# Moving the row-maxima stacking DMAs from the SP queue to the ScalarE queue, with their semaphore waits

A Trainium2 kernel in raw Bass, reviewed for correctness before it was run.

## The reference

~~~python
import numpy as np
import jax
import jax.numpy as jnp
def _softmax(x, axis=-1):
    return jax.nn.softmax(x, axis=axis)
def _gelu(x):
    return jax.nn.gelu(x, approximate=True)
def _silu(x):
    return jax.nn.silu(x)
def _sigmoid(x):
    return jax.nn.sigmoid(x)
def _layernorm(x, axis=-1, eps=1e-05):
    m = jnp.mean(x, axis=axis, keepdims=True)
    v = jnp.var(x, axis=axis, keepdims=True)
    return (x - m) / jnp.sqrt(v + eps)
def _scatter_add(tgt, idx, src, axis=0):
    return tgt.at[idx].add(src)
def _segment_sum(src, seg, n):
    return jax.ops.segment_sum(src, seg, n)
kernel_name = 'mk_seq_postln_d1_jaxref_r8_047b36'
def setup_inputs(seed: int=0):
    np.random.seed(seed)
    _w = jnp.asarray
    def _L0_attn_setup():
        import jax, jax.numpy as jnp
        import numpy as np
        B, T, C = (4, 256, 128)
        NH = 16
        HS = C // NH
        key = jax.random.key(seed)
        k1, k2, k3, k4, k5 = jax.random.split(key, 5)
        s_in = 1.0 / np.sqrt(C)
        x = jax.random.normal(k1, (B, T, C), dtype=jnp.float32)
        w_attn = jax.random.normal(k2, (C, 3 * C), dtype=jnp.float32) * s_in
        b_attn = jnp.zeros((3 * C,), dtype=jnp.float32)
        w_proj = jax.random.normal(k3, (C, C), dtype=jnp.float32) * s_in
        b_proj = jnp.zeros((C,), dtype=jnp.float32)
        return {'x': x, 'w_attn': w_attn, 'b_attn': b_attn, 'w_proj': w_proj, 'b_proj': b_proj}
    _L0_attn_in = _L0_attn_setup()
    def _L0_ffn_setup():
        import jax, jax.numpy as jnp
        import numpy as np
        DIM = 128
        def _reference_tuple_inner(x, W_r, W_k, W_v, mu_r, mu_k):
            B, T, C = x.shape
            x_prev = jnp.concatenate([jnp.zeros((B, 1, C), x.dtype), x[:, :-1, :]], axis=1)
            xr = mu_r * x + (1.0 - mu_r) * x_prev
            xk = mu_k * x + (1.0 - mu_k) * x_prev
            r = jax.nn.sigmoid(jnp.einsum('btc,dc->btd', xr, W_r))
            k = jnp.einsum('btc,dc->btd', xk, W_k)
            k_act = jnp.square(jax.nn.relu(k))
            out = r * jnp.einsum('btc,dc->btd', k_act, W_v)
            new_state = x[:, -1, :]
            return (out, new_state)
        key = jax.random.key(seed)
        ks = jax.random.split(key, 6)
        B, T, C = (8, 256, DIM)
        x = jax.random.normal(ks[0], (B, T, C), dtype=jnp.float32)
        s = 1.0 / np.sqrt(C)
        W_r = jax.random.uniform(ks[1], (C, C), jnp.float32, -s, s)
        W_k = jax.random.uniform(ks[2], (C, C), jnp.float32, -s, s)
        W_v = jax.random.uniform(ks[3], (C, C), jnp.float32, -s, s)
        mu_r = jax.random.uniform(ks[4], (C,), jnp.float32)
        mu_k = jax.random.uniform(ks[5], (C,), jnp.float32)
        return {'x': x, 'W_r': W_r, 'W_k': W_k, 'W_v': W_v, 'mu_r': mu_r, 'mu_k': mu_k}
    _L0_ffn_in = _L0_ffn_setup()
    _d = {'L0_attn_x': _L0_attn_in['x'], 'L0_attn_w_attn': _L0_attn_in['w_attn'], 'L0_attn_b_attn': _L0_attn_in['b_attn'], 'L0_attn_w_proj': _L0_attn_in['w_proj'], 'L0_attn_b_proj': _L0_attn_in['b_proj'], 'L0_ffn_W_r': _L0_ffn_in['W_r'], 'L0_ffn_W_k': _L0_ffn_in['W_k'], 'L0_ffn_W_v': _L0_ffn_in['W_v'], 'L0_ffn_mu_r': _L0_ffn_in['mu_r'], 'L0_ffn_mu_k': _L0_ffn_in['mu_k']}
    _x0 = _d['L0_attn_x']
    _d['L0_attn_x'] = jax.random.normal(jax.random.fold_in(jax.random.key(seed), 1), (8, 512, 128), dtype=_x0.dtype)
    del _x0
    return _d
def reference(L0_attn_x, L0_attn_w_attn, L0_attn_b_attn, L0_attn_w_proj, L0_attn_b_proj, L0_ffn_W_r, L0_ffn_W_k, L0_ffn_W_v, L0_ffn_mu_r, L0_ffn_mu_k):
    def _L0_attn_ref(x, w_attn, b_attn, w_proj, b_proj):
        import jax, jax.numpy as jnp
        import numpy as np
        B, T, C = (4, 256, 128)
        NH = 16
        HS = C // NH
        Bsz, Tlen, Cdim = x.shape
        qkv = x @ w_attn + b_attn
        q, k, v = jnp.split(qkv, 3, axis=2)
        def heads(t):
            return t.reshape(Bsz, Tlen, NH, HS).transpose(0, 2, 1, 3)
        q, k, v = (heads(q), heads(k), heads(v))
        scale = 1.0 / np.sqrt(HS).astype(np.float32)
        att = jnp.einsum('bhqd,bhkd->bhqk', q, k) * scale
        causal = jnp.tril(jnp.ones((Tlen, Tlen), dtype=bool))
        att = jnp.where(causal, att, -jnp.inf)
        att = jax.nn.softmax(att, axis=-1)
        y = jnp.einsum('bhqk,bhkd->bhqd', att, v)
        y = y.transpose(0, 2, 1, 3).reshape(Bsz, Tlen, Cdim)
        return y @ w_proj + b_proj
    def _L0_ffn_ref(x, W_r, W_k, W_v, mu_r, mu_k):
        import jax, jax.numpy as jnp
        import numpy as np
        DIM = 128
        def _reference_tuple_inner(x, W_r, W_k, W_v, mu_r, mu_k):
            B, T, C = x.shape
            x_prev = jnp.concatenate([jnp.zeros((B, 1, C), x.dtype), x[:, :-1, :]], axis=1)
            xr = mu_r * x + (1.0 - mu_r) * x_prev
            xk = mu_k * x + (1.0 - mu_k) * x_prev
            r = jax.nn.sigmoid(jnp.einsum('btc,dc->btd', xr, W_r))
            k = jnp.einsum('btc,dc->btd', xk, W_k)
            k_act = jnp.square(jax.nn.relu(k))
            out = r * jnp.einsum('btc,dc->btd', k_act, W_v)
            new_state = x[:, -1, :]
            return (out, new_state)
        return _reference_tuple_inner(x, W_r, W_k, W_v, mu_r, mu_k)[0]
    x = L0_attn_x
    x = _layernorm(x + _L0_attn_ref(x, L0_attn_w_attn, L0_attn_b_attn, L0_attn_w_proj, L0_attn_b_proj), axis=-1)
    x = _layernorm(x + _L0_ffn_ref(x, L0_ffn_W_r, L0_ffn_W_k, L0_ffn_W_v, L0_ffn_mu_r, L0_ffn_mu_k), axis=-1)
    return x
_drawn_inputs = setup_inputs
def setup_inputs(seed=0):
    import zlib
    import numpy as np
    out = dict(_drawn_inputs(seed))
    spreads = {'L0_attn_b_attn': (0.0, 0.1), 'L0_attn_b_proj': (0.0, 0.1)}
    factors = {'L0_ffn_W_r': 3.02, 'L0_ffn_mu_r': 6.064}
    for name, (base, spread) in spreads.items():
        noise = np.random.default_rng([zlib.crc32(name.encode()), seed]).standard_normal(out[name].shape)
        drawn = base * np.exp(spread * noise) if base else spread * noise
        out[name] = jnp.asarray(drawn.astype(out[name].dtype))
    for name, factor in factors.items():
        out[name] = (out[name] * factor).astype(out[name].dtype)
    return out
~~~

## The kernel before

This version passed the check below.

Parts that the change does not touch are left out, as marked.

~~~python
from contextlib import ExitStack
import concourse.bass as bass
from concourse import mybir
F32 = mybir.dt.float32
BF16 = mybir.dt.bfloat16
U32 = mybir.dt.uint32
ALU = mybir.AluOpType
ACT = mybir.ActivationFunctionType
P = 128
NB, T, C = 8, 512, 128
NH = 16
HD = C // NH
NT = T // P
HG = 4
SLOTS = NH // HG
SCALE = float(HD) ** -0.5
EPS = 1e-5
LOWEST = -3.4e38
MASKED = -1e30
Q_PARTS = (0, 0, 0, 1, 1, 2)
K_PARTS = (0, 1, 2, 0, 1, 0)
MAX_ROW = len(Q_PARTS) * HD
PAIRS = SLOTS // 2
VW = 32
PCOL = (0, 512, 1024, 896)
PW = 1280
EX_PAIR = ([(0, 1), (0, 3)], [(1, 0)], [(0, 0)], [(0, 2), (1, 2)], [(1, 1), (1, 3)])
MX_PAIR = ([(0, 2)], [(0, 3)], [(1, 3)], [(0, 0), (1, 0)], [(1, 2)], [(0, 1), (1, 1)])
EX_FILLS = [[(2 * p + h, t) for h, t in fill] for p in range(HG // 2) for fill in EX_PAIR]
MX_FILLS = [[(2 * p + h, t) for h, t in fill] for p in range(HG // 2) for fill in MX_PAIR]
EX_UNITS, MX_UNITS = len(EX_FILLS), len(MX_FILLS)
STEPS = MX_UNITS
NO_EX = (7, 8)
EX_AT = {step: u for u, step in enumerate(s for s in range(STEPS) if s not in NO_EX)}
PV_AT = {1: 0, 3: 1, 7: 2, 9: 3}
PE_AT = {"maxT0": 2, "xT": 4, "q": 7, "k": 10, "Y1": 12, "maxT1": 16, "ynT": 17, "proj": 20, "v": 23, "maxT2": 26,
         "x1T": 30, "Y0": 35, "kT": 38, "maxT3": 41, "r": 42, "kv": 44}
ACT_AT = {"maxT0": 2, "xT": 4, "q": 6, "sums1": 9, "k": 11, "q_mid": 12, "k_mid": 15, "maxT1": 16, "ynT": 16, "norm2":
          20, "norm2b": 23, "v": 25, "maxT2": 26, "share0": 31, "share1": 32, "sums0": 33, "share2": 36, "share3": 37,
          "kT": 38, "maxT3": 40, "r": 41}
DVE_AT = {"aggregates2": 0, "q": 10, "Y1": 11, "k": 12, "add1": 20, "stats1": 22, "stats1b": 22, "aggregates1": 23,
          "norm1b": 26, "norm1": 27, "Y0": 35, "gated": 44, "add2": 46, "stats2": 47, "stats2b": 47}
POOL_AT = {"deviations2": 0, "residual": 1, "q_low": 2, "k_low": 3, "deviations1": 6, "mix1": 7, "mix0": 9, "squares":
           9}
MX_BANKS = 3
EX_BANKS = 2
def head_of(g, h):
    return h * SLOTS + g
SHARED_ORDER = sorted(PE_AT, key=PE_AT.get)
HEAD_ORDER = "xT q k v wT bp maxT3".split()
TAIL_ORDER = ["Y1"]
SHARED_BANK = dict.fromkeys("maxT0 xT q Y1 maxT1 proj v maxT2 Y0 kT maxT3 kv wT".split(), 0) | \
    dict.fromkeys("k ynT x1T r bp".split(), 1)
def shared_uses():
# ... lines 55 to 58 left out
    for b in range(NB):
        for name in SHARED_ORDER:
            prev_missing = b == 0 and name in ("Y1", "ynT", "proj", "x1T", "kT", "r", "kv")
            next_missing = b == NB - 1 and name in ("xT", "q", "k", "v", "maxT3")
            if not (prev_missing or next_missing):
                n[SHARED_BANK[name]] += 1
# ... lines 65 to 69 left out
SHARED_USES = shared_uses()
LOOP_FROM, LOOP_TO = 2, 6
def shared_use(name, b):
    if isinstance(b, int):
        return SHARED_USES[b, name]
    first = SHARED_USES[LOOP_FROM, name]
    per = SHARED_USES[LOOP_FROM + 1, name] - first
    return (b - LOOP_FROM) * per + first
def wait(eng, sem, value):
    if not isinstance(value, int) or value > 0:
# ... lines 80 to 84 left out
def block_kernel(nc, x, w_attn, b_attn, w_proj, b_proj, W_r, W_k, W_v, mu_r, mu_k, out):
    with ExitStack() as ctx:
        def sb(name, shape, dt=F32):
            return ctx.enter_context(nc.sbuf_tensor(name, shape, dt))
        def sem(name):
            return ctx.enter_context(nc.semaphore(name))
# ... lines 91 to 116 left out
        k_rest = sb("k_rest", [P, T])
        q_st = [sb(f"q_st{i}", [P, NH, T], BF16) for i in range(2)]
        k_st = [sb(f"k_st{i}", [P, NH, T], BF16) for i in range(2)]
        vals = [sb(f"vals{i}", [P, NT, NH, VW]) for i in range(2)]
# ... lines 121 to 141 left out
        m_part = sb("m_part", [P, NT, 2, HG], BF16)
        m_rows = sb("m_rows", [2 * HG, T], BF16)
        probs = [sb(f"probs{i}", [P, HG, PW]) for i in range(2)]
        yT = sb("yT", [P, T])
        rden = sb("rden", [P, NT, HG, 2])
        def bank_of(name):
            return ctx.enter_context(nc.psum_tensor(name, [P, T], F32))
        mx_ps = [bank_of(f"mx_ps{i}") for i in range(MX_BANKS)]
        ex_ps = [bank_of(f"ex_ps{i}") for i in range(EX_BANKS)]
        pv_ps = bank_of("pv_ps")
        sh_ps = [bank_of(f"sh_ps{i}") for i in range(2)]
        w_in_loaded, w_loaded = sem("w_in_loaded"), sem("w_loaded")
        b_qk_loaded, vecs_loaded = sem("b_qk_loaded"), sem("vecs_loaded")
        xin_loaded = [sem(f"xin_loaded{i}") for i in range(2)]
        xres_loaded = [sem(f"xres_loaded{i}") for i in range(2)]
        consts_g = sem("consts_g")
        mask_ready = sem("mask_ready")
        consts_v = sem("consts_v")
        ones_stacked = [sem(f"ones_stacked{i}") for i in range(2)]
        q_stacked, k_stacked = sem("q_stacked"), sem("k_stacked")
        rows_stacked = sem("rows_stacked")
        mx_full, mx_read = sem("mx_full"), sem("mx_read")
        ex_full, exp_done = sem("ex_full"), sem("exp_done")
        m_hi, m_parts = sem("m_hi"), sem("m_parts")
        causal = sem("causal")
        pv_done, yT_done, rden_done = sem("pv_done"), sem("yT_done"), sem("rden_done")
        sh_full = [sem(f"sh_full{i}") for i in range(2)]
        sh_read = [sem(f"sh_read{i}") for i in range(2)]
        high = [sem("q_high"), sem("k_high")]
        mid = [sem("q_mid"), sem("k_mid")]
        low = [sem("q_low"), sem("k_low")]
        xres_ready = sem("xres_ready")
        bn = [sem("bn1"), sem("bn2")]
        mean_var = [sem("mean_var1"), sem("mean_var2")]
        var_ready = [sem("var_ready1"), sem("var_ready2")]
        rstd_ready = [sem("rstd_ready1"), sem("rstd_ready2")]
        neg_mean_ready, shift_ready = sem("neg_mean_ready"), sem("shift_ready")
        x1_done, o_done, h2_done = sem("x1_done"), sem("o_done"), sem("h2_done")
        key_shares, mixed = sem("key_shares"), sem("mixed")
        kact_done = sem("kact_done")
        stored = sem("stored")
        yn_half, ynT_half, proj_half = sem("yn_half"), sem("ynT_half"), sem("proj_half")
        ynT_copied, h1_half, x1T_half = sem("ynT_copied"), sem("h1_half"), sem("x1T_half")
        prev_half, mixed_half, kT_half = sem("prev_half"), sem("mixed_half"), sem("kT_half")
        relu_half = sem("relu_half")
        kact_half, r_half, gate_half = sem("kact_half"), sem("r_half"), sem("gate_half")
        kv_half, gated_half, h2_half = sem("kv_half"), sem("gated_half"), sem("h2_half")
        passed_v, passed_g, passed_s = sem("passed_v"), sem("passed_g"), sem("passed_s")
        x_d = x.rearrange("b (t p) c -> b p t c", p=P)
        out_d = out.rearrange("b (t p) c -> b p t c", p=P)
        Q_DMAS = 16 * (len(Q_PARTS) + 1)
        K_DMAS = 16 * len(K_PARTS)
        def fixed(b):
            return isinstance(b, int)
        def has_prev(b):
            return not fixed(b) or b >= 1
        def has_next(b):
            return not fixed(b) or b <= NB - 2
        def exists(b, g):
            return not fixed(b) or 0 <= SLOTS * b + g < NB * SLOTS
        def over_sequences(eng, body):
            for b in range(LOOP_FROM):
                body(b, b % 2)
            with eng.Fori(LOOP_FROM // 2, LOOP_TO // 2) as i:
                for par in range(2):
                    body(i * 2 + par, par)
            for b in range(LOOP_TO, NB):
                body(b, b % 2)
        def ex_bank(b, g, u):
            deep = fixed(b) and b == NB - 1 and g >= SLOTS - 2
            banks = ex_ps + mx_ps if deep else ex_ps
            before = EX_BANKS if deep and g == SLOTS - 2 and u < EX_BANKS else len(banks)
            return banks[u % len(banks)], before
        def wait_full(eng, name, b):
            i = SHARED_BANK[name]
            wait(eng, sh_full[i], shared_use(name, b))
            return sh_ps[i], sh_read[i]
        def wait_read(eng, name, b):
            wait(eng, sh_read[SHARED_BANK[name]], shared_use(name, b))
        ynT_ps = x1T_ps = kv_ps = [mx_ps[0], ex_ps[0]]
        proj_ps = kT_ps = [mx_ps[1], ex_ps[1]]
        r_ps = [mx_ps[2], pv_ps]
        HALF = T // 2
        half_tiles = lambda half: range(half * NT // 2, (half + 1) * NT // 2)
        half_cols = lambda half: slice(half * HALF, (half + 1) * HALF)
        in_bank = lambda t: slice(t * P % HALF, t * P % HALF + P)
        block = ctx.enter_context(nc.Block())
        @block.sync
        def _(sp):
            def stack(which, part, b, par):
                if part == 0:
                    wait_apart(sp, exp_done, (b - 1) * (SLOTS * EX_UNITS), passed_s)
                if which == 0 and part == 0:
                    sp.dma_start(q_st[par][MAX_ROW:MAX_ROW + 2, :, :], zero_b[:, :]).then_inc(q_stacked, 16)
                st, part_of, sem_of = ((q_st[par], q_part, q_stacked), (k_st[par], k_part, k_stacked))[which]
                wait(sp, (high, mid, low)[part][which], b + 1)
                for band, band_part in enumerate((Q_PARTS, K_PARTS)[which]):
                    if band_part == part:
                        sp.dma_start(st[band * HD:(band + 1) * HD, :, :], part_of[:, part, :]).then_inc(sem_of, 16)
            def stack_maxima(b, par, g, step_b, name):
                wait_read(sp, name, step_b)
                first = head_of(g, 0)
                sp.dma_start(q_st[par][MAX_ROW:MAX_ROW + 2, first::SLOTS, :],
                             m_rows[:, :]).then_inc(rows_stacked, 16)
            def store(b):
                wait(sp, o_done, b * NT + NT)
                sp.dma_start(out_d[b], o_sb[:, :, :]).then_inc(stored, 16)
            sp.dma_start(x_in[0][:, :, :], x_d[0]).then_inc(xin_loaded[0], 16)
            sp.dma_start(w_in[:, :], w_attn).then_inc(w_in_loaded, 16)
            sp.dma_start(b_q[:, :], b_attn[0:C].rearrange("(h d a) -> d h a", d=HD, a=1),
                         allow_slow_non_contiguous=True).then_inc(b_qk_loaded, 16)
            sp.dma_start(b_k[:, :], b_attn[C:2 * C].rearrange("(h d a) -> d h a", d=HD, a=1),
                         allow_slow_non_contiguous=True).then_inc(b_qk_loaded, 16)
            for w, wd in enumerate((W_r, W_k, W_v)):
                sp.dma_start(w_ffn[:, w, :], wd).then_inc(w_loaded, 16)
            sp.dma_start(w_o[:, :], w_proj).then_inc(w_loaded, 16)
            sp.dma_start(b_v[:, :], b_attn[2 * C:3 * C].rearrange("(p a) -> p a", a=1)).then_inc(vecs_loaded, 16)
            sp.dma_start(b_o[:, :], b_proj.partition_broadcast(P)).then_inc(vecs_loaded, 16)
            for i, m in enumerate((mu_r, mu_k)):
                sp.dma_start(mu[i][:, :], m.rearrange("(p a) -> p a", a=1)).then_inc(vecs_loaded, 16)
            sp.wait_ge(consts_g, 5)
            sp.dma_start(k_st[0][MAX_ROW:MAX_ROW + 2, :, :], neg_one[:, :]).then_inc(ones_stacked[0], 16)
            sp.wait_ge(consts_v, 4)
            for part in range(3):
                for which in range(2):
                    stack(which, part, 0, 0)
            sp.dma_start(x_in[1][:, :, :], x_d[1]).then_inc(xin_loaded[1], 16)
            sp.wait_ge(consts_g, 11)
            sp.dma_start(k_st[1][MAX_ROW:MAX_ROW + 2, :, :], neg_one[:, :]).then_inc(ones_stacked[1], 16)
            sp.wait_ge(consts_v, 8)
            stack_maxima(0, 0, 0, -1, "maxT3")
            def body(b, par):
                for g in range(SLOTS):
                    if g == 0:
                        if not fixed(b) or b >= 2:
                            wait_read(sp, "proj", b - 1)
                        sp.dma_start(x_res[par][:, :, :], x_d[b]).then_inc(xres_loaded[par], 16)
                    if exists(b, g + 1):
                        if g < SLOTS - 1:
                            stack_maxima(b, par, g + 1, b, f"maxT{g}")
                        else:
                            stack_maxima(b + 1, 1 - par, 0, b, f"maxT{g}")
                    if g == 0 and has_next(b):
                        for part in range(2):
                            for which in range(2):
                                stack(which, part, b + 1, 1 - par)
                    elif g == 1 and has_next(b):
                        for which in range(2):
                            stack(which, 2, b + 1, 1 - par)
                    if g == 2 and (not fixed(b) or b >= 2):
                        store(b - 2)
                    if g == 3 and (not fixed(b) or b + 2 < NB):
                        wait_read(sp, "xT", b - 1)
                        sp.dma_start(x_in[par][:, :, :], x_d[b + 2]).then_inc(xin_loaded[par], 16)
            over_sequences(sp, body)
            store(NB - 2)
            for half in range(2):
                tiles = half_tiles(half)
                sp.wait_ge(o_done, (NB - 1) * NT + tiles.stop)
                sp.dma_start(out_d[NB - 1][:, tiles.start:tiles.stop, :], o_sb[:, tiles.start:tiles.stop, :]
                             ).then_inc(stored, 16)
            sp.wait_ge(stored, 16 * (NB + 1))
        @block.tensor
        def _(pe):
            mm = pe.matmul
            def bank(name, b):
                i = SHARED_BANK[name]
                wait(pe, sh_read[i], shared_use(name, b) - 1)
                return sh_ps[i], sh_full[i]
            def transpose4(name, b, src):
                ps, full = bank(name, b)
                for t in range(NT):
                    last = pe.transpose(ps[:, t * P:(t + 1) * P], src(t), ident[:, :])
                last.then_inc(full, 1)
            def product4(name, b, lhs, rhs):
                ps, full = bank(name, b)
                for t in range(NT):
                    last = mm(ps[:, t * P:(t + 1) * P], lhs[:, t * P:(t + 1) * P], rhs, start=True, stop=True)
                last.then_inc(full, 1)
            def product(name, b, lhs, rhs):
                ps, full = bank(name, b)
                mm(ps[:, :], lhs, rhs, start=True, stop=True).then_inc(full, 1)
            def x_transposed(step_b, b, par):
                wait(pe, xin_loaded[par], (b // 2 + 1) * 16 if fixed(b) else (b - par) * 8 + 16)
                transpose4("xT", step_b, lambda t: x_in[par][:, t, :])
            def queries(step_b):
# ... lines 328 to 333 left out
            def maxima(b, par, g, u):
                if g == 0 and u == 0:
                    wait(pe, q_stacked, b * Q_DMAS + Q_DMAS)
                    wait(pe, k_stacked, b * K_DMAS + K_DMAS)
                wait(pe, mx_read, b * (SLOTS * MX_UNITS) + (g * MX_UNITS + u - MX_BANKS + 1))
                ps, at = mx_ps[u % MX_BANKS], 0
                for h, t in MX_FILLS[u]:
                    n, hd = (t + 1) * P, head_of(g, h)
                    last = mm(ps[:, at:at + n], q_st[par][:, hd, t * P:(t + 1) * P], k_st[par][:, hd, 0:n],
                              start=True, stop=True)
                    at += n
                last.then_inc(mx_full, 1)
            def logits(b, par, g, u):
                if u == 0:
                    wait(pe, rows_stacked, b * (SLOTS * 16) + (g * 16 + 16))
                (ps, before), at = ex_bank(b, g, u), 0
                wait(pe, exp_done, b * (SLOTS * EX_UNITS) + (g * EX_UNITS + u - before + 1))
                if ps in mx_ps:
                    wait(pe, mx_read, NB * SLOTS * MX_UNITS)
                for h, t in EX_FILLS[u]:
                    n, hd = T - t * P, head_of(g, h)
                    last = mm(ps[:, at:at + n], k_st[par][:, hd, t * P:(t + 1) * P], q_st[par][:, hd, t * P:T],
                              start=True, stop=True)
                    at += n
# ... lines 358 to 365 left out
            def weighted_values(b, par, g, t):
                wait(pe, causal, b * (SLOTS * 2 * NT) + (g * 2 * NT + NT + t + 1))
                if t == 0 and g % 2 == 0:
                    wait(pe, yT_done, b * PAIRS + g // 2)
                if t == 0 and g == 0:
                    wait_read(pe, "v", b - 1)
                for h in range(HG):
                    last = mm(pv_ps[h * VW:(h + 1) * VW, t * P:T], vals[par][:, t, head_of(g, h), :],
                              probs[g % 2][:, h, PCOL[t]:PCOL[t] + T - t * P],
                              start=(t == 0 and g % 2 == 0), stop=(t == NT - 1 and g % 2 == 1),
                              skip_group_check=True)
                if t == NT - 1:
# ... lines 378 to 400 left out
            x_transposed(-1, 0, 0)
            pe.wait_ge(consts_v, 3)
            queries(-1)
            keys(-1)
# ... lines 405 to 409 left out
            last.then_inc(full, 1)
            pe.wait_ge(consts_v, 5)
            ps, full = bank("bp", -1)
            mm(ps[:, 0:C], b_v_wide[:, :], w_o[:, :], start=True, stop=True).then_inc(full, 1)
# ... lines 414 to 417 left out
            for u in range(MX_UNITS):
                maxima(0, 0, 1, u)
                if u == 3:
                    max_transposed("maxT3", -1, 0, 0)
            pe.wait_ge(ones_stacked[1], 16)
            def body(b, par):
                for g in range(SLOTS):
                    for step in range(STEPS):
                        if step in EX_AT:
                            logits(b, par, g, EX_AT[step])
                        if exists(b, g + 2):
                            if g < 2:
                                maxima(b, par, g + 2, step)
                            else:
                                maxima(b + 1, 1 - par, g - 2, step)
                        if step in PV_AT and exists(b, g - 1):
                            if g:
                                weighted_values(b, par, g - 1, PV_AT[step])
                            else:
                                weighted_values(b - 1, 1 - par, SLOTS - 1, PV_AT[step])
                        at = g * STEPS + step
                        if at == PE_AT[f"maxT{g}"] and exists(b, g + 1):
                            max_transposed(f"maxT{g}", b, b, g + 1)
                        if at == PE_AT["Y0"]:
                            back_to_rows("Y0", b, b, 0)
# ... lines 443 to 483 left out
                for t in half_tiles(half):
                    last = pe.transpose(x1T_ps[half][:, in_bank(t)], x1[:, t, :], ident[:, :])
                last.then_inc(x1T_half, 1)
            for half in range(2):
                cols = half_cols(half)
                pe.wait_ge(mixed_half, 2 * half + 1)
                mm(kT_ps[half][:, 0:HALF], w_ffnT[:, 1, :], mixT[1][:, cols], start=True, stop=True
                   ).then_inc(kT_half, 1)
                pe.wait_ge(mixed_half, 2 * half + 2)
                for t in half_tiles(half):
                    last = mm(r_ps[half][:, in_bank(t)], mixT[0][:, t * P:(t + 1) * P], w_ffnT[:, 0, :],
                              start=True, stop=True)
                last.then_inc(r_half, 1)
            for half in range(2):
                pe.wait_ge(kact_half, half + 1)
                for t in half_tiles(half):
                    last = mm(kv_ps[half][:, in_bank(t)], kact[:, t * P:(t + 1) * P], w_ffnT[:, 2, :],
                              start=True, stop=True)
                last.then_inc(kv_half, 1)
        @block.scalar
        def _(act):
            def copy(name, b, dst, cols=T):
                ps, read = wait_full(act, name, b)
                act.activation(dst, ps[0:dst.shape[0], 0:cols], ACT.Copy).then_inc(read, 1)
            def exps(b, g, u):
                if u == 0:
                    wait(act, pv_done, b * SLOTS + (g - 1))
                wait(act, ex_full, b * (SLOTS * EX_UNITS) + (g * EX_UNITS + u + 1))
                src = ex_bank(b, g, u)[0][:, :]
                (h, t), *more = EX_FILLS[u]
                if (h + 1, t) in more:
                    src = src.rearrange("p (h q) -> p h q", h=2)
                    dst = probs[g % 2][:, h:h + 2, PCOL[t]:PCOL[t] + T - t * P]
                else:
                    dst = probs[g % 2][:, h, PCOL[t]:PCOL[t] + T]
                act.activation(dst, src, ACT.Exp, scale=SCALE).then_inc(exp_done, 1)
            def max_rows(name, step_b, n):
                wait(act, rows_stacked, n * 16)
                copy(name, step_b, m_rows[:, :])
            def sums(b, j):
                wait(act, pv_done, b * SLOTS + (2 * j + 2))
                if j == 1:
                    wait_full(act, "Y0", b)
                elif has_prev(b):
                    wait_full(act, "Y1", b)
                act.activation(yT[:, :], pv_ps[:, :], ACT.Copy).then_inc(yT_done, 1)
            q_and_k = (("q", q_part, q_rest, b_q), ("k", k_part, k_rest, b_k))
            def highs(i, step_b, b):
                name, part, _, bias = q_and_k[i]
                wait(act, (q_stacked, k_stacked)[i], b * (Q_DMAS, K_DMAS)[i])
                ps, _ = wait_full(act, name, step_b)
                act.activation(part[:, 0, :], ps[:, :], ACT.Identity, bias=bias[:, 0:1]).then_inc(high[i], 1)
            def mids(i, step_b, b):
                name, part, rest, _ = q_and_k[i]
                wait_read(act, name, step_b)
                act.activation(part[:, 1, :], rest[:, :], ACT.Copy).then_inc(mid[i], 1)
            def values(step_b, b, par):
                wait(act, pv_done, b * SLOTS - SLOTS)
                ps, read = wait_full(act, "v", step_b)
                dst = vals[par][:, :, :, :].rearrange("p t (i s) w -> p (t i) s w", s=2)
                src = ps[:, :].rearrange("p (i s d) -> p i s d", s=2, d=HD)
                for s in range(2):
                    last = act.activation(dst[:, :, s, s * HD:(s + 1) * HD], src[:, :, s, :], ACT.Copy)
                last.then_inc(read, 1)
            def share(i, step_b, b):
                wait(act, mixed, b * 2)
                ps, read = wait_full(act, "x1T", step_b)
                m = 1 - i // 2
                if i % 2 == 0:
                    act.activation(mix_cur[m][:, :], ps[:, :], ACT.Copy, scale=mu[m][:, 0:1])
                else:
                    act.activation(mix_prev[m][:, 1:T], ps[:, 0:T - 1], ACT.Copy, scale=mu_rest[m][:, 0:1]
                                   ).then_inc(key_shares if i == 1 else read, 1)
            def ffn_normed(b, tiles):
                wait(act, stored, b * 16)
                wait(act, shift_ready, b + 1)
                for t in tiles:
                    act.activation(o_sb[:, t, :], h2[:, t, :], ACT.Identity, scale=rstd[1][:, t:t + 1],
                                   bias=shift[:, t:t + 1]).then_inc(o_done, 1)
            def rectify(step_b):
                ps, read = wait_full(act, "kT", step_b)
                act.activation(relu[:, :], ps[:, :], ACT.Relu).then_inc(read, 1)
            def gates(step_b):
                ps, read = wait_full(act, "r", step_b)
                act.activation(gate[:, :, :], ps[:, :].rearrange("p (t c) -> p t c", t=NT), ACT.Tanh, scale=0.5
                               ).then_inc(read, 1)
            copy("xT", -1, xT[:, :])
            act.wait_ge(b_qk_loaded, 32)
            highs(0, -1, 0)
            highs(1, -1, 0)
            mids(0, -1, 0)
            mids(1, -1, 0)
            act.wait_ge(consts_g, 10)
            values(-1, 0, 0)
            copy("wT", -1, w_ffnT[:, :, :].rearrange("p w c -> p (w c)"), 3 * C)
            max_rows("maxT3", -1, 0)
            act.wait_ge(consts_g, 14)
            act.wait_ge(consts_v, 7)
            def body(b, par):
                for g in range(SLOTS):
                    for step in range(STEPS):
                        if step in EX_AT:
                            exps(b, g, EX_AT[step])
                        at = g * STEPS + step
                        if at == ACT_AT[f"maxT{g}"] and exists(b, g + 1):
                            max_rows(f"maxT{g}", b, b * SLOTS + (g + 1))
                        if not fixed(b) or b >= 2:
                            if at == ACT_AT["norm2"]:
                                ffn_normed(b - 2, (0, 1))
                            if at == ACT_AT["norm2b"]:
                                ffn_normed(b - 2, (2, 3))
                        if at == ACT_AT["sums0"]:
                            sums(b, 0)
                        if at == ACT_AT["sums1"] and has_prev(b):
                            sums(b - 1, 1)
                        if has_next(b):
                            if at == ACT_AT["xT"]:
                                copy("xT", b, xT[:, :])
                            for i, name in enumerate(("q", "k")):
                                if at == ACT_AT[name]:
                                    highs(i, b, b + 1)
                                if at == ACT_AT[f"{name}_mid"]:
                                    mids(i, b, b + 1)
                            if at == ACT_AT["v"]:
                                values(b, b + 1, 1 - par)
                        if has_prev(b):
                            if at == ACT_AT["ynT"]:
                                copy("ynT", b, ynT[:, :])
                            for i in range(4):
                                if at == ACT_AT[f"share{i}"]:
                                    share(i, b, b - 1)
                            if at == ACT_AT["kT"]:
                                rectify(b)
                            if at == ACT_AT["r"]:
                                gates(b)
            over_sequences(act, body)
            last_b = NB - 1
            sums(last_b, 1)
            ffn_normed(last_b - 1, range(NT))
            for half in range(2):
                cols = half_cols(half)
                act.wait_ge(ynT_half, half + 1)
                act.activation(ynT[:, cols], ynT_ps[half][:, 0:HALF], ACT.Copy).then_inc(ynT_copied, 1)
            for half in range(2):
                first, n = (1, HALF) if half == 0 else (HALF + 1, HALF - 1)
                act.wait_ge(x1T_half, half + 1)
                for i in (1, 0):
                    act.activation(mix_prev[i][:, first:first + n], x1T_ps[half][:, 0:n], ACT.Copy,
                                   scale=mu_rest[i][:, 0:1]).then_inc(prev_half, 1)
            for half in range(2):
# ... lines 634 to 641 left out
        def _(dve):
            def reduce_maxima(b, g, u):
                wait_apart(dve, mx_full, b * (SLOTS * MX_UNITS) + (g * MX_UNITS + u + 1), passed_v)
                at = 0
                for h, t in MX_FILLS[u]:
# ... lines 647 to 668 left out
            def normalise(name, step_b, b, j):
# ... lines 670 to 673 left out
                wait(dve, rden_done, b * PAIRS + (j + 1))
                if j == 0 and has_prev(b):
                    wait_full(dve, "ynT", step_b)
                dst = yn[:, :, :].rearrange("p t (h g d) -> p (t h) g d", h=HG, d=HD)[:, :, 2 * j:2 * j + 2, :]
# ... lines 678 to 682 left out
            def aggregates(i, b):
                wait(dve, rstd_ready[i], b)
                wait_apart(dve, bn[i], b * NT + NT, passed_v)
                for t in range(NT):
                    dve.bn_aggr(mv[i][:, t, :], stats[i][:, t, :]).then_inc(mean_var[i], 1)
# ... lines 688 to 720 left out
            def ffn_aggregates(b):
                aggregates(1, b)
            dve.memset(q_st[0][:, 0:NH // 2, :].bitcast(U32), 0).then_inc(consts_v, 1)
            dve.wait_ge(w_in_loaded, 16)
            for i, w in enumerate((w_q, w_k)):
                dve.tensor_copy(w[:, :].rearrange("p (d h) -> p d h", d=HD),
                                w_in[:, i * C:(i + 1) * C].rearrange("p (h d) -> p d h", d=HD)).then_inc(consts_v, 1)
            dve.memset(q_st[0][:, NH // 2:NH, :].bitcast(U32), 0).then_inc(consts_v, 1)
            dve.wait_ge(vecs_loaded, 64)
            dve.tensor_copy(b_v_wide[:, :], b_v[:, 0:1].to_broadcast([P, P])).then_inc(consts_v, 1)
            for i in range(2):
                dve.tensor_scalar(mu_rest[i][:, :], mu[i][:, :], -1.0, 1.0, ALU.mult, ALU.add).then_inc(consts_v, 1)
            dve.wait_ge(b_qk_loaded, 32)
            rests(0, -1, 0)
            rests(1, -1, 0)
            for i, (part, rest) in enumerate(((q_part, q_rest), (k_part, k_rest))):
                dve.wait_ge(mid[i], 1)
                dve.tensor_tensor(part[:, 2, :], rest[:, :], part[:, 1, :], ALU.subtract).then_inc(low[i], 1)
            dve.memset(q_st[1][:, :, :].bitcast(U32), 0).then_inc(consts_v, 1)
            ps, read = wait_full(dve, "bp", -1)
            dve.tensor_tensor(b_out[:, :], ps[:, 0:C], b_o[:, :], ALU.add).then_inc(read, 1)
            dve.wait_ge(mask_ready, 2)
            for g in range(2):
                for u in range(MX_UNITS):
                    reduce_maxima(0, g, u)
                max_parts(0, g, "maxT3" if g else None, -1)
            def body(b, par):
                for g in range(SLOTS):
                    for step in range(STEPS):
                        if exists(b, g + 2):
                            if g < 2:
                                reduce_maxima(b, g + 2, step)
                            else:
                                reduce_maxima(b + 1, g - 2, step)
                        at = g * STEPS + step
# ... lines 756 to 764 left out
                        if has_prev(b):
# ... lines 766 to 785 left out
                            if at == DVE_AT["stats2b"]:
                                ffn_statistics(b - 1, (2, 3))
                    if exists(b, g + 2):
                        if g < 2:
                            max_parts(b, g + 2, f"maxT{g}", b)
                        else:
                            max_parts(b + 1, g - 2, f"maxT{g}", b)
            over_sequences(dve, body)
            last_b = NB - 1
# ... lines 795 to 856 left out
        def _(pool):
            def zero_behind(b, g, pair):
                wait_apart(pool, exp_done, b * (SLOTS * EX_UNITS) + (g * EX_UNITS + 5 * pair + 5), passed_g)
                for t in range(NT):
                    blocks = probs[g % 2][:, 2 * pair:2 * pair + 2, PCOL[t]:PCOL[t] + P]
# ... lines 862 to 867 left out
            def residual_biased(b, par):
                wait(pool, xres_loaded[par], (b // 2 + 1) * 16 if fixed(b) else (b - par) * 8 + 16)
                pool.tensor_tensor(x_res[par][:, :, :], x_res[par][:, :, :],
                                   b_out[:, :].unsqueeze(1).to_broadcast([P, NT, C]), ALU.add).then_inc(xres_ready, 1)
            def deviations(i, b):
                wait(pool, mean_var[i], b * NT + NT)
                wait_apart(pool, (x1_done, o_done)[i], b * NT, passed_g)
                pool.tensor_scalar(var_eps[i][:, :], mv[i][:, :, 1], EPS, None, ALU.add).then_inc(var_ready[i], 1)
                if i == 1:
# ... lines 877 to 883 left out
            def mix(i, step_b, b):
                if i == 1:
                    wait(pool, key_shares, b + 1)
                else:
                    wait_read(pool, "x1T", step_b)
                if has_prev(b):
# ... lines 890 to 925 left out
            def others(b, par, at):
                if at == POOL_AT["deviations2"] and (not fixed(b) or b >= 2):
                    deviations(1, b - 2)
                if at == POOL_AT["residual"]:
# ... lines 930 to 964 left out
_INS = ["L0_attn_x", "L0_attn_w_attn", "L0_attn_b_attn", "L0_attn_w_proj", "L0_attn_b_proj",
        "L0_ffn_W_r", "L0_ffn_W_k", "L0_ffn_W_v", "L0_ffn_mu_r", "L0_ffn_mu_k"]
def kernel(**inputs):
# ... lines 968 to 973 left out
    for name in _INS:
        a = _np.ascontiguousarray(inputs[name])
        arrays[f"in_{name}_dram"] = a
        args.append(nc.dram_tensor(f"in_{name}_dram", a.shape, _mybir.dt.from_np(a.dtype), kind="ExternalInput").ap())
    shape = inputs["L0_attn_x"].shape
    args.append(nc.dram_tensor("out_0_dram", shape, _mybir.dt.float32, kind="ExternalOutput").ap())
# ... lines 980 to 983 left out
~~~

## The change

The DMAs that place the maximum rows `m_rows` into the two extra rows of `q_st` move from the SP queue to ScalarE, the engine that writes `m_rows`. In `body` each is issued one step after its `max_rows` copy, so SP is free of waits on the maxima and can run ahead with the query and key stacks. Before the first group of each sequence ScalarE waits on `q_stacked`, so that the zero fill of those rows has landed before the maxima overwrite it. A new semaphore `passed_a` serves `wait_apart` on ScalarE.

~~~diff
--- before.py
+++ after.py
@@ -185,9 +185,9 @@
         prev_half, mixed_half, kT_half = sem("prev_half"), sem("mixed_half"), sem("kT_half")
         relu_half = sem("relu_half")
         kact_half, r_half, gate_half = sem("kact_half"), sem("r_half"), sem("gate_half")
         kv_half, gated_half, h2_half = sem("kv_half"), sem("gated_half"), sem("h2_half")
-        passed_v, passed_g, passed_s = sem("passed_v"), sem("passed_g"), sem("passed_s")
+        passed_v, passed_g, passed_s, passed_a = sem("passed_v"), sem("passed_g"), sem("passed_s"), sem("passed_a")
         x_d = x.rearrange("b (t p) c -> b p t c", p=P)
         out_d = out.rearrange("b (t p) c -> b p t c", p=P)
         Q_DMAS = 16 * (len(Q_PARTS) + 1)
         K_DMAS = 16 * len(K_PARTS)
@@ -237,13 +237,8 @@
                 wait(sp, (high, mid, low)[part][which], b + 1)
                 for band, band_part in enumerate((Q_PARTS, K_PARTS)[which]):
                     if band_part == part:
                         sp.dma_start(st[band * HD:(band + 1) * HD, :, :], part_of[:, part, :]).then_inc(sem_of, 16)
-            def stack_maxima(b, par, g, step_b, name):
-                wait_read(sp, name, step_b)
-                first = head_of(g, 0)
-                sp.dma_start(q_st[par][MAX_ROW:MAX_ROW + 2, first::SLOTS, :],
-                             m_rows[:, :]).then_inc(rows_stacked, 16)
             def store(b):
                 wait(sp, o_done, b * NT + NT)
                 sp.dma_start(out_d[b], o_sb[:, :, :]).then_inc(stored, 16)
             sp.dma_start(x_in[0][:, :, :], x_d[0]).then_inc(xin_loaded[0], 16)
@@ -267,21 +262,14 @@
                     stack(which, part, 0, 0)
             sp.dma_start(x_in[1][:, :, :], x_d[1]).then_inc(xin_loaded[1], 16)
             sp.wait_ge(consts_g, 11)
             sp.dma_start(k_st[1][MAX_ROW:MAX_ROW + 2, :, :], neg_one[:, :]).then_inc(ones_stacked[1], 16)
-            sp.wait_ge(consts_v, 8)
-            stack_maxima(0, 0, 0, -1, "maxT3")
             def body(b, par):
                 for g in range(SLOTS):
                     if g == 0:
                         if not fixed(b) or b >= 2:
                             wait_read(sp, "proj", b - 1)
                         sp.dma_start(x_res[par][:, :, :], x_d[b]).then_inc(xres_loaded[par], 16)
-                    if exists(b, g + 1):
-                        if g < SLOTS - 1:
-                            stack_maxima(b, par, g + 1, b, f"maxT{g}")
-                        else:
-                            stack_maxima(b + 1, 1 - par, 0, b, f"maxT{g}")
                     if g == 0 and has_next(b):
                         for part in range(2):
                             for which in range(2):
                                 stack(which, part, b + 1, 1 - par)
@@ -519,8 +507,15 @@
                 act.activation(dst, src, ACT.Exp, scale=SCALE).then_inc(exp_done, 1)
             def max_rows(name, step_b, n):
                 wait(act, rows_stacked, n * 16)
                 copy(name, step_b, m_rows[:, :])
+            def stack_maxima(b, par, g, step_b, name):
+                if g == 0:
+                    wait_apart(act, q_stacked, b * Q_DMAS + 16, passed_a)
+                wait_read(act, name, step_b)
+                first = head_of(g, 0)
+                act.dma_start(q_st[par][MAX_ROW:MAX_ROW + 2, first::SLOTS, :],
+                              m_rows[:, :]).then_inc(rows_stacked, 16)
             def sums(b, j):
                 wait(act, pv_done, b * SLOTS + (2 * j + 2))
                 if j == 1:
                     wait_full(act, "Y0", b)
@@ -576,8 +571,9 @@
             act.wait_ge(consts_g, 10)
             values(-1, 0, 0)
             copy("wT", -1, w_ffnT[:, :, :].rearrange("p w c -> p (w c)"), 3 * C)
             max_rows("maxT3", -1, 0)
+            stack_maxima(0, 0, 0, -1, "maxT3")
             act.wait_ge(consts_g, 14)
             act.wait_ge(consts_v, 7)
             def body(b, par):
                 for g in range(SLOTS):
@@ -586,8 +582,13 @@
                             exps(b, g, EX_AT[step])
                         at = g * STEPS + step
                         if at == ACT_AT[f"maxT{g}"] and exists(b, g + 1):
                             max_rows(f"maxT{g}", b, b * SLOTS + (g + 1))
+                        if at == ACT_AT[f"maxT{g}"] + 1 and exists(b, g + 1):
+                            if g < SLOTS - 1:
+                                stack_maxima(b, par, g + 1, b, f"maxT{g}")
+                            else:
+                                stack_maxima(b + 1, 1 - par, 0, b, f"maxT{g}")
                         if not fixed(b) or b >= 2:
                             if at == ACT_AT["norm2"]:
                                 ffn_normed(b - 2, (0, 1))
                             if at == ACT_AT["norm2b"]:
~~~

## The check

The check is the build for the chip, then a run in the instruction-level simulator with its race detector on. The run must end, and the outputs must be finite and agree with the reference within bounds. The ways it can end:

A. it passes
B. a data race: two accesses to the same memory (SBUF, PSUM or DRAM) that nothing orders, a PSUM bank conflict among them
C. a semaphore race: a wait that different increments can meet, or an increment or clear that is not ordered with a wait and can change what the wait sees
D. deadlock or hang: instructions wait on each other for ever, whether the build finds the cycle, the simulator stops, or the run times out
E. NaN or inf turns up in an output or on the way
F. wrong values: finite, but they differ from the reference by more than the check allows
G. a read of memory that was never written or still holds another tile's data, or an access out of bounds
H. the build refuses the kernel: no space, an operand or instruction that the hardware rules do not allow, or a check of the builder such as low-precision accumulation
I. the chip stops the program with an error

## The review, before the run

**Issue points and counts.** `STEPS` is 12. The new triggers at 3, 17, 27 and 41 fall in g = 0, 1, 2, 3, the same group as their `max_rows` at 2, 16, 26 and 40. The `exists(b, g + 1)` guard matches on both, and the last one (b=7, g=3) is skipped on both. There is one DMA per group, 32 in all. `max_rows` n waits for `n * 16` on `rows_stacked`, and DMA n is issued after it, so at most one is in flight. PE's wait of `b*64 + g*16 + 16` still matches. Safe.

**m_rows.** ScalarE writes it. `wait_read(act, name, step_b)` then waits for that copy's own completion before the DMA is issued. That increment comes from an earlier ScalarE instruction, so there is no deadlock. Safe.

**Zero fill against maxima in q_st.** The maxima depend on PE, which waited for `b * Q_DMAS + Q_DMAS` before `maxima`, so the order exists transitively. The added wait at `b * Q_DMAS + 16` is weak by itself. The zero DMA and three band DMAs of part 0 share `q_stacked`, and partial DMA counts do not say whose data landed (the Trainium skill, "DMA: Bandwidth & Descriptors"). It is late enough to be harmless.

**What SP lost.** The deleted prologue lines were `sp.wait_ge(consts_v, 8)` and `stack_maxima(0, 0, 0, -1, "maxT3")`. The `consts_v` increments on DVE are:
- first half of `q_st[0]`: 1
- `w_q`, `w_k`: 2, 3
- second half of `q_st[0]`: 4
- `b_v_wide`: 5
- `mu_rest`: 6, 7
- `dve.memset(q_st[1][:, :, :].bitcast(U32), 0)`: 8

Value 8 therefore guarded `q_st[1]`, which SP writes next. No SP wait on 8 remains.

**SP in body(0), g=0.** The `x_res` load has no wait at b=0. Then `stack(0, 0, 1, 1)` calls `wait_apart(sp, exp_done, 0, passed_s)`, which orders nothing. It immediately issues `sp.dma_start(q_st[par][MAX_ROW:MAX_ROW + 2, :, :], zero_b[:, :])` into `q_st[1]`. The `high` wait comes after this DMA.

SP's latest knowledge of DVE is `low[1] >= 1`. DVE signals that with the `tensor_tensor` just before the memset. `consts_g` 11 comes from Pool and very probably covers `k_st[1]`; it gives no visible order with the memset.

The memset covers 16*512 bf16, or 4096 words per partition. At one word per cycle and 0.96 GHz that is about 4.3 us. SP issues the zero DMA a few DMAs after `low[1]`, so the two can overlap in rows 48-49 of `q_st[1]`. Both write zero, so values survive, but two unordered writes are a data race. Before the change both the explicit wait and the `maxT3` and `maxT0` reads closed it.

The band DMAs into `q_st[1]` need `high` at 2, which follows exps(0), the maxima and DVE's later work. They are ordered after the memset.

**Second loss at the same place.** The zero DMA for b=1 also adds 16 to `q_stacked`. PE's first wait is 112, from seven DMAs of b=0. SP no longer waits until that has passed, so the eighth DMA could stand in for the last band. That is a semaphore race. For b>=1 the `exp_done` wait restores the order, because PE passed `maxima(b, 0, 0)` before its last logits of b-1.

**Other reuse.** In steady state the zero fill of `q_st[1-par]` waits for all exps of b-1, which cover logits and `rows_stacked`. `x_in` and `x_res` keep their own `xT` and `proj` waits. Shapes, dtypes and numerics are unchanged, and ScalarE may issue DMAs.

**Least trust:** SP's first zero fill of `q_st[1]`, unordered with DVE's memset. The DMA's write precedes its increment, so the memory conflict should show before the semaphore one.

A 5%, B 70%, C 19%, D 2%, E 0.5%, F 1.5%, G 1%, H 0.5%, I 0.5%.
Forecast: B.

## The result

The version failed with a data race.

~~~text
RaceCondition: Single-core race (core 0)
WRITE(q_st1) without proper synchronization with prior op WRITE(q_st1) which is DVE instruction #12, but this WRITE is only synchronized with DVE instructions through #11. The current op is SDMA packets on HWDGE queue of SP (qSPDynamicHW) engines 0,1 (#29 on engine 0).
Prior Instruction I-4504 : DVE Memset out=[dt.uint32@q_st1_set:[[4096, 128], [1, 4096]]] mode=Const constant=0  update:S[consts_v]++1
Current Instruction I-90 :  SP DMACopy out=[dt.bfloat16@q_st1_set+393216:[[8192, 2], [512, 16], [1, 512]]] in=[dt.bfloat16@zero_b_set:[[512, 32], [1, 1], [1, 512]]] queue=qSPDynamicHW mode=Copy oob_is_err=True cce_op=AluOpType.bypass single_packet=False ant_dge_precooked=False  update:S[q_stacked]+=16
~~~

## The repair

A later version passed the same check. Against the failing version:

~~~diff
--- before.py
+++ after.py
@@ -180,19 +180,19 @@
         key_shares, mixed = sem("key_shares"), sem("mixed")
         kact_done = sem("kact_done")
         stored = sem("stored")
         yn_half, ynT_half, proj_half = sem("yn_half"), sem("ynT_half"), sem("proj_half")
         ynT_copied, h1_half, x1T_half = sem("ynT_copied"), sem("h1_half"), sem("x1T_half")
         prev_half, mixed_half, kT_half = sem("prev_half"), sem("mixed_half"), sem("kT_half")
         relu_half = sem("relu_half")
         kact_half, r_half, gate_half = sem("kact_half"), sem("r_half"), sem("gate_half")
         kv_half, gated_half, h2_half = sem("kv_half"), sem("gated_half"), sem("h2_half")
-        passed_v, passed_g, passed_s, passed_a = sem("passed_v"), sem("passed_g"), sem("passed_s"), sem("passed_a")
+        passed_v, passed_g, passed_s = sem("passed_v"), sem("passed_g"), sem("passed_s")
         x_d = x.rearrange("b (t p) c -> b p t c", p=P)
         out_d = out.rearrange("b (t p) c -> b p t c", p=P)
         Q_DMAS = 16 * (len(Q_PARTS) + 1)
         K_DMAS = 16 * len(K_PARTS)
         def fixed(b):
             return isinstance(b, int)
         def has_prev(b):
             return not fixed(b) or b >= 1
         def has_next(b):
@@ -225,22 +225,22 @@
         half_tiles = lambda half: range(half * NT // 2, (half + 1) * NT // 2)
         half_cols = lambda half: slice(half * HALF, (half + 1) * HALF)
         in_bank = lambda t: slice(t * P % HALF, t * P % HALF + P)
         block = ctx.enter_context(nc.Block())
         @block.sync
         def _(sp):
             def stack(which, part, b, par):
                 if part == 0:
                     wait_apart(sp, exp_done, (b - 1) * (SLOTS * EX_UNITS), passed_s)
+                st, part_of, sem_of = ((q_st[par], q_part, q_stacked), (k_st[par], k_part, k_stacked))[which]
+                wait(sp, (high, mid, low)[part][which], b + 1)
                 if which == 0 and part == 0:
                     sp.dma_start(q_st[par][MAX_ROW:MAX_ROW + 2, :, :], zero_b[:, :]).then_inc(q_stacked, 16)
-                st, part_of, sem_of = ((q_st[par], q_part, q_stacked), (k_st[par], k_part, k_stacked))[which]
-                wait(sp, (high, mid, low)[part][which], b + 1)
                 for band, band_part in enumerate((Q_PARTS, K_PARTS)[which]):
                     if band_part == part:
                         sp.dma_start(st[band * HD:(band + 1) * HD, :, :], part_of[:, part, :]).then_inc(sem_of, 16)
             def store(b):
                 wait(sp, o_done, b * NT + NT)
                 sp.dma_start(out_d[b], o_sb[:, :, :]).then_inc(stored, 16)
             sp.dma_start(x_in[0][:, :, :], x_d[0]).then_inc(xin_loaded[0], 16)
             sp.dma_start(w_in[:, :], w_attn).then_inc(w_in_loaded, 16)
             sp.dma_start(b_q[:, :], b_attn[0:C].rearrange("(h d a) -> d h a", d=HD, a=1),
@@ -257,18 +257,19 @@
             sp.wait_ge(consts_g, 5)
             sp.dma_start(k_st[0][MAX_ROW:MAX_ROW + 2, :, :], neg_one[:, :]).then_inc(ones_stacked[0], 16)
             sp.wait_ge(consts_v, 4)
             for part in range(3):
                 for which in range(2):
                     stack(which, part, 0, 0)
             sp.dma_start(x_in[1][:, :, :], x_d[1]).then_inc(xin_loaded[1], 16)
             sp.wait_ge(consts_g, 11)
             sp.dma_start(k_st[1][MAX_ROW:MAX_ROW + 2, :, :], neg_one[:, :]).then_inc(ones_stacked[1], 16)
+            sp.wait_ge(consts_v, 8)
             def body(b, par):
                 for g in range(SLOTS):
                     if g == 0:
                         if not fixed(b) or b >= 2:
                             wait_read(sp, "proj", b - 1)
                         sp.dma_start(x_res[par][:, :, :], x_d[b]).then_inc(xres_loaded[par], 16)
                     if g == 0 and has_next(b):
                         for part in range(2):
                             for which in range(2):
@@ -503,20 +504,18 @@
                     src = src.rearrange("p (h q) -> p h q", h=2)
                     dst = probs[g % 2][:, h:h + 2, PCOL[t]:PCOL[t] + T - t * P]
                 else:
                     dst = probs[g % 2][:, h, PCOL[t]:PCOL[t] + T]
                 act.activation(dst, src, ACT.Exp, scale=SCALE).then_inc(exp_done, 1)
             def max_rows(name, step_b, n):
                 wait(act, rows_stacked, n * 16)
                 copy(name, step_b, m_rows[:, :])
             def stack_maxima(b, par, g, step_b, name):
-                if g == 0:
-                    wait_apart(act, q_stacked, b * Q_DMAS + 16, passed_a)
                 wait_read(act, name, step_b)
                 first = head_of(g, 0)
                 act.dma_start(q_st[par][MAX_ROW:MAX_ROW + 2, first::SLOTS, :],
                               m_rows[:, :]).then_inc(rows_stacked, 16)
             def sums(b, j):
                 wait(act, pv_done, b * SLOTS + (2 * j + 2))
                 if j == 1:
                     wait_full(act, "Y0", b)
                 elif has_prev(b):
~~~

## Which parts matter

Each of these was run through the same check:

- only the part of the repair at lines 234 to 237 (from `if which == 0 and part == 0:`) of the failing version: passed the check
- only the part of the repair at lines 266 to 266 (from `def body(b, par):`) of the failing version: failed with a semaphore race ("SemaphoreRace: SP (I-91) increments semaphore 113:q_stacked from 112 to 128 and is not ordered after PE (I-328)'s wait for it >= 112, which can be met by SP (I-67) (incremented it to 16), SP (I-69) (incremented it to 32), SP (I-70) (incremented it to 48), SP (I-71) (incremented it to 64), SP (I-77) (incremented it to 80), SP (I-78) (incremented it to 96), SP (I-83) (incremented it to 112) and also by SP (I-69) (incremented it to 32), SP (I-70) (incremented it to 48), SP (I-71) (incremented it to 64), SP (I-77) (incremented it to 80), SP (I-78) (increment")
- only the part of the repair at lines 512 to 513 (from `if g == 0:`) of the failing version: failed with a data race, as before

## Why

The fault is the SP stream that remains after `stack_maxima` leaves it. The deleted prologue lines `sp.wait_ge(consts_v, 8)` and `stack_maxima(0, 0, 0, -1, "maxT3")`, and the `maxT0` call in body(0), also held back SP's next writes.

The eighth `consts_v` increment belongs to `dve.memset(q_st[1][:, :, :].bitcast(U32), 0)`. Without that wait, SP's last tie to DVE is `low[1] >= 1` in `stack(1, 2, 0, 0)`. The `tensor_tensor` that signals it stands directly before the memset. The tool says the same: the prior op is DVE #12 and SP is synchronized through #11.

SP then loads `x_in[1]`, waits for `consts_g` 11, writes the `k_st[1]` rows and loads `x_res` with no wait at b = 0. Next is `stack(0, 0, 1, 1)`. Its `exp_done` target is `(b - 1) * (SLOTS * EX_UNITS)`, which is 0 for b = 1, so it orders nothing.

The DMA from `zero_b` stands before `wait(sp, (high, mid, low)[part][which], b + 1)` and goes out at once. Its offset 393216 is 48 * 8192, so it writes rows 48 and 49. The memset covers all 128 partitions of `q_st[1]`. Nothing orders these two writes.

The same DMA has a second fault. `Q_DMAS` is 16 * 7 = 112, and PE waits for that value before its first `maxima`. The DMA takes `q_stacked` from 112 to 128 with nothing placing it after PE's wait. Its 16 could therefore be counted in place of part of sequence 0's stack. In the old version SP's `maxT3` and `maxT0` reads followed PE's first maxima, so they closed this too.

**The repair.** The runs of parts decide.

- Lines 234 to 237 alone pass. They put the zero DMA behind `high[0] >= 2`. ScalarE gives that increment in `highs(0, 0, 1)`, which itself waits for `q_stacked` 112 and for PE's `q` bank of step 7 in body(0).
  - PE by then has passed the 112 wait.
  - PE has also passed `maxima(0, 0, 1, 0)`, which waits for `mx_read` 12 + 0 - 3 + 1 = 10. Those reads come from `reduce_maxima`, after the memset in DVE's code.
  - One moved wait thus supplies both missing orders. It is a cure, not a way of silencing the check.
- `sp.wait_ge(consts_v, 8)` alone orders the two memory writes, and the run then stops at the semaphore race. It reports I-91 raising `q_stacked` from 112 to 128 against PE's wait. This line is half a cure, and is redundant beside the moved lines.
- Removing `wait_apart(act, q_stacked, b * Q_DMAS + 16, passed_a)` alone leaves the data race as before. The passing part kept that wait and `passed_a`, so neither has to do with the fault.

**Not settled.** The bodies of `wait_apart`, `rests` and `queries`, and the rest of `reduce_maxima` after its first lines, are left out above. The PE and DVE links of the chain rest on the visible call order and the step tables. Whether later sequences need the `high` wait, or `exp_done` alone would hold them, is not run.

## On a chip

The overlapping writes would probably leave right values, since the memset writes zero and `zero_b` by its name does too, though its fill is left out above. The semaphore fault is a real hazard: the Trainium skill's "DMA: Bandwidth & Descriptors" says that DMAs in flight on one semaphore can fill each other's count, and that the issuing sequencer writes 16 - k at once, which is 14 for this DMA on engines 0,1. PE could then read `q_st[0]` before a band has fully landed, but no chip run is shown.

## The review in hindsight

The review was right, and named both the reported race and the one behind it. The deciding step was to ask what the deleted lines had ordered besides the moved DMA. It listed the `consts_v` increments and found that "Value 8 therefore guarded `q_st[1]`, which SP writes next."

It then put numbers into body(0): `wait_apart(sp, exp_done, 0, passed_s)` orders nothing, and the `high` wait comes after the DMA. It placed SP's last tie to DVE at `low[1]`, which is the "#11" of the message, and the conflict in rows 48-49, which is the printed offset.

Its second finding, that "the eighth DMA could stand in for the last band", is what the run with only the `consts_v` wait reported. It also judged the new ScalarE wait on `q_stacked` harmless, and the passing part kept that wait.

Its claim that `exp_done` restores the order for b >= 1 agrees with the code shown, but no run tests it alone.

## What to carry to other kernels

When work moves from one queue to another, list every wait that leaves with it and ask which later instructions of the old queue relied on it. Put the first trip's numbers into the waits that remain, since a target of 0 orders nothing. For each DMA on a shared counting semaphore, check that it is ordered after the wait for the previous total, or after the landing of all the DMAs which that total counts, as well as after earlier reads and writes of the memory it touches. Here a wait for the memset alone only uncovered the semaphore race.
